# A change to a kernel

A Trainium2 kernel in raw Bass. Each change is traced through the code before it is run; then its result is given, and at the end why.

## The inputs

From the reference program:

~~~python
kernel_name = 'mk_adj_resnorm_d2_adj_512_050c91'
_drawn_inputs = setup_inputs
def setup_inputs(seed: int = 0):
    np.random.seed(seed)
    _w = jnp.asarray
    def _rec_inputs():
        import jax
        import jax.numpy as jnp
        _gk = jax.random.key(seed)
        x = -0.0002928 + 1 * jax.random.normal(jax.random.fold_in(_gk, 1), (3327, 512), jnp.float32)
        _a = jax.random.bernoulli(jax.random.fold_in(_gk, 2), 0.00961827, (3327, 3327))
        _af = _a.astype(jnp.float32)
        adj = _af
        return x, adj
    x, adj = _rec_inputs()
    def _L0_gnn_setup():
        import jax, jax.numpy as jnp
        import numpy as np
        N = 8192
        D = 512
        L = 2
        NEG_SLOPE = 0.01
        def _gat_layer(x, W, adj):
            proj = x @ W
            Wh, Ws = jnp.split(proj, 2, axis=-1)
            scores = Wh @ Ws.T
            a = jax.nn.softmax(scores, axis=-1) * adj
            out = a @ Wh
            out = out + x
            return jax.nn.leaky_relu(out, NEG_SLOPE)
        key = jax.random.key(seed)
        k1, k2, k3 = jax.random.split(key, 3)
        inputs = jax.random.normal(k1, (N, D), dtype=jnp.float32)
        adj = jax.random.randint(k2, (N, N), 0, 2).astype(jnp.float32)
        W_stack = jax.random.normal(k3, (L, D, 2 * D), dtype=jnp.float32) * (1.0 / np.sqrt(D))
        return {'inputs': inputs, 'adj': adj, 'W_stack': W_stack}
    _L0_gnn_all = _L0_gnn_setup()
    _L0_gnn_in = {k: v for k, v in _L0_gnn_all.items() if k in ('W_stack', )}
    del _L0_gnn_all
    def _L1_gnn_setup():
        import jax, jax.numpy as jnp
        import numpy as np
        def _bin_sign(v):
            return jnp.sign(v)
        def _bin_sign_z(v):
            return jnp.maximum(jnp.sign(v), 0.0)
        key = jax.random.key(seed)
        k1, k2, k3 = jax.random.split(key, 3)
        N, D_IN, D_OUT = (8192, 512, 512)
        x = jax.random.normal(k1, (N, D_IN), dtype=jnp.float32)
        support = jax.random.uniform(k2, (N, N), dtype=jnp.float32)
        weight = jax.random.normal(k3, (D_OUT, D_IN), dtype=jnp.float32)
        return {'x': x, 'support': support, 'weight': weight}
    _L1_gnn_all = _L1_gnn_setup()
    _L1_gnn_in = {k: v for k, v in _L1_gnn_all.items() if k in ('weight', )}
    del _L1_gnn_all
    return {
        "x": x,
        "adj": adj,
        "L0_gnn_W_stack": _L0_gnn_in["W_stack"],
        "L1_gnn_weight": _L1_gnn_in["weight"],
    }
def setup_inputs(seed=0):
    import zlib
    import numpy as np
    out = dict(_drawn_inputs(seed))
    spreads = {}
    factors = {}
    for name, (base, spread) in spreads.items():
        noise = np.random.default_rng([zlib.crc32(name.encode()), seed]).standard_normal(out[name].shape)
        drawn = base * np.exp(spread * noise) if base else spread * noise
        out[name] = jnp.asarray(drawn.astype(out[name].dtype))
    for name, factor in factors.items():
        out[name] = (out[name] * factor).astype(out[name].dtype)
    return out
~~~

## The kernel

This version passes the check below. Parts that the changes do not touch are left out, as marked.

~~~python
import math
from contextlib import ExitStack
import concourse.bass as bass
from concourse import mybir
from concourse.alu_op_type import AluOpType as ALU
ACT = mybir.ActivationFunctionType
F32 = mybir.dt.float32
F32R = mybir.dt.float32r
F16 = mybir.dt.float16
BF16 = mybir.dt.bfloat16
U16 = mybir.dt.uint16
U32 = mybir.dt.uint32
AX_X = mybir.AxisListType.X
REDUCE_MAX = bass.bass_isa.ReduceOp.max
P = 128
HI, LO = 0, 1
# ... lines 17 to 20 left out
TOP = 2.0 ** 14
VALUE_TOP = 2.0 ** 12
LOWEST = -3.0e38
LEAST_BOUND = 1e-15
LOW_BITS = 0xFFFF
EXPONENT_BITS = 0x7F800000
# ... lines 27 to 60 left out
    def link(self, instruction):
        self.done += 1
        instruction.then_inc(self.sem, 1)
        self.engine.wait_ge(self.sem, self.base + self.done)
def build(nc, N, x, adj, adj_t, w_stack, weight, out):
    NP, D = x.shape
    T = NP // P
    DC = D // P
    J = T // 2
    LAYERS = w_stack.shape[0]
    assert T == 4 * WIDE + 2 and D == BANK
    with ExitStack() as whole:
        def sem(name):
            return whole.enter_context(nc.semaphore(name))
        def keep(name, shape, dt):
            return whole.enter_context(nc.sbuf_tensor(name, shape, dt))
        kept = {
            "scales": keep("scales", [P, LAYERS, 8], F32),
# ... lines 79 to 98 stand in the diff
        sems["probs_ready"] = [[sem(f"probs_ready{b}{u}") for u in (0, 1)] for b in range(LAG)]
        dram = {
            "out": out, "x_first": x, "adj": adj, "adj_t": adj_t, "w_stack": w_stack, "weight": weight,
# ... lines 102 to 108 left out
        with ExitStack() as s:
            values_at = ceil_div(nc.sbuf_base, 32) * 32
            held = {
                "values": s.enter_context(nc.sbuf_tensor("values", [P, T, 2, D], F16)),
                "keys_t": s.enter_context(nc.sbuf_tensor("keys_t", [P, 2, 7, 2, 2 * WIDE * P], F16)),
# ... lines 114 to 116 left out
            def small(name, shape, dt):
                return s.enter_context(nc.sbuf_tensor(name, shape, dt))
            def at(offset, name, shape, dt):
                return nc.alloc_sbuf_tensor_at(name, shape, dt, offset=ARENA + offset)
            projects = [project(nc, sems, layer, dram, kept, held, small, at, T, DC, D) for layer in range(LAYERS)]
            held["products_r"] = nc.alloc_sbuf_tensor_at("products_r", [P, T, D], F32R, offset=values_at)
            signs = {}
            binary = binary_layer(nc, sem, sems, LAYERS, dram, kept, held, small, at, signs, T, DC, D)
            attends = [attend(nc, sems, layer, LAYERS, dram, kept, held, small, at, projects[layer],
# ... lines 126 to 128 left out
            with nc.Block() as block:
# ... lines 130 to 152 left out
                @block.tensor
                def _(pe):
                    for layer in range(LAYERS):
# ... lines 156 to 162 stand in the diff
WIDE = 6
LAG = 3
RING, X_RING, FILL = 4, 3, 5
# ... lines 166 to 173 left out
    return sum(len(cast_steps(layer, pair, layers, pairs)) for pair in range(pairs))
# ... lines 175 to 178 left out
    AT_X16, AT_X_T, AT_KB, AT_KB + 8192, AT_KB + 14336, AT_VB, AT_KEY_ROWS, AT_KEY_ROWS + 4096)
AT_PEAKS = AT_KEY_ROWS + 6144
AT_LAST_KEYS, AT_LAST_SUMS = AT_W16 + 8192, AT_W16 + 12288
# ... lines 182 to 188 stand in the diff
    x_in = dram["x_first"] if layer == 0 else dram["x_mid"]
    (w_loaded, w_seen, w_peak, w_peak_all, w_scale_ready, w_hi, w_split, squared, norm_peak, norm_all,
     row_scale_ready, evict_ready) = (
        sems[n] for n in ("w_loaded", "w_seen", "w_peak", "w_peak_all", "w_scale_ready", "w_hi", "w_split", "squared",
                          "norm_peak", "norm_all", "row_scale_ready", "evict_ready"))
    x_loaded, x_turned = sems["x_loaded"], sems["x_turned"]
    x_hi, x_lo, rows_made, rows_copied, keys_summed, queries_begun, queries_summed = (
        sems[n] for n in ("x_hi", "x_lo", "rows_made", "rows_copied", "keys_summed", "queries_begun",
                          "queries_summed"))
    keys_hi, keys_lo, values_hi, values_lo, sums_hi, sums_lo = (
        sems[n] for n in ("keys_hi", "keys_lo", "values_hi", "values_lo", "sums_hi", "sums_lo"))
    keys_turned, sums_stored = sems["keys_turned"], sems["sums_stored"]
    mixed, accumulated, scores_read, stored, adj_checked, masked = (
        sems[n] for n in ("mixed", "accumulated", "scores_read", "stored", "adj_checked", "masked"))
    W2 = w_stack.shape[2]
    H = D // 2
    J = T // 2
    PIECES = W2 * DC // D
    FIRST = 4
    LOADS_AHEAD = 11
    first_pair, first_tile = layer * J, layer * T
# ... lines 210 to 212 left out
    w16 = at(AT_W16, f"w16_p{layer}", [P, 2, DC, W2], F16)
    x16 = at(AT_X16, f"x16_p{layer}", [P, X_RING, 2, D], F16)
    x_t = at(AT_X_T, f"x_t_p{layer}", [P, RING, 2 * DC, P], F16)
# ... lines 216 to 220 left out
    last_key_rows = at(AT_LAST_KEYS, f"last_key_rows_p{layer}", [P, 2, 4 * H], F16)
    last_sum_rows = at(AT_LAST_SUMS, f"last_sum_rows_p{layer}", [P, 2, 4 * H], F16)
    x_t_last = keys_last[:].rearrange("p h c n -> p (h c n)").rearrange("p (t k n) -> p t k n", t=2, k=2 * DC)
# ... lines 224 to 229 stand in the diff
    pairs_in = x_in.rearrange("(j two p) d -> j p two d", p=P, two=2)
    if layer == 0:
        w_raw = keys_t[:].rearrange("p h b c n -> p (h b c n)")[:, 0:2 * DC * W2].bitcast(F32)
        w_raw = w_raw.rearrange("p (c n) -> p c n", n=W2)
    else:
        peak_row, w_peak_out, w_peak_in = dram["peak_row"], sems["w_peak_out"], sems["w_peak_in"]
        w_peaks = at(AT_PEAKS, f"w_peaks_p{layer}", [P, P], F32)
        w_piece = at(AT_W_PIECE, f"w_piece_p{layer}", [P, D], F32)
    chain = Chain(None, sems["project_chain"][layer])
    def landed_turn(t):
        g = first_tile + t
        return 16 * (g // RING + 1)
    def turn_sem(t):
        return x_turned[(first_tile + t) % RING]
    def load_sem(i):
        return x_loaded[(first_pair + i) % RING]
    def landed_load(i):
        return 16 * ((first_pair + i) // RING + 1)
    def piece_sem(n):
        return w_loaded[n % DC]
    def landed_piece(n):
        return 16 * (n // DC + 2)
    def piece_of(k):
        return k // 2, slice(k % 2 * D, (k % 2 + 1) * D)
# ... lines 254 to 260 stand in the diff
    def see_piece(dve, k):
# ... lines 262 to 275 stand in the diff
        for half in (HI, LO):
            sp.wait_ge(keys_turned[half], 16 * layer * (J - 1))
        sp.dma_start(w_peaks[:], peak_row.partition_broadcast(P)).then_inc(w_peak_in, 16)
# ... lines 279 to 297 stand in the diff
        c, cols = piece_of(k)
        dve.wait_ge(w_hi, 2 * DC + k + 1)
        dve.scalar_tensor_tensor(out=w16[:, LO, c, cols], in0=w_piece[:], scalar=scales[:, W_SCALE:W_SCALE + 1],
                                 in1=w16[:, HI, c, cols], op0=ALU.mult, op1=ALU.subtract).then_inc(w_split, 1)
    def top_over_root(dve, out, squared_norms, spare):
        bits = spare.bitcast(U32)
        chain.link(dve.tensor_scalar(spare, squared_norms, LEAST_BOUND * LEAST_BOUND, None, ALU.max))
        chain.link(dve.tensor_scalar(bits, bits, 24, None, ALU.logical_shift_right))
        chain.link(dve.tensor_scalar(bits, bits, -1.0, TOP_OVER_ROOT, ALU.mult, ALU.add))
        return dve.tensor_scalar(out.bitcast(U32), bits, 23, None, ALU.logical_shift_left)
    def scale_rows(dve, tiles):
        top_over_root(dve, row_scale[:, tiles], norms2[:, tiles], roots[:, 0, tiles]).then_inc(row_scale_ready, 1)
    def scale_early_rows(dve):
        scale_rows(dve, slice(0, early))
    def scale_layer(dve):
# ... lines 313 to 318 stand in the diff
        chain.link(dve.tensor_scalar(facts[:, 7:8], facts[:, 7:8], VALUE_TOP / TOP / math.sqrt(D), None, ALU.mult))
        chain.link(dve.tensor_tensor(scales[:, SCALE:SCALE + 1].bitcast(U32), facts[:, 7:8].bitcast(U32),
                                     exponent[:, 0:1], ALU.bitwise_and))
        chain.link(dve.reciprocal(facts[:, 8:9], scales[:, W_SCALE:W_SCALE + 1]))
# ... lines 323 to 329 stand in the diff
        chain.link(dve.tensor_scalar(scales[:, NEG_INV2:NEG_INV2 + 1],
                                     scales[:, KEY_SCALE_INV2:KEY_SCALE_INV2 + 1], -1.0, None, ALU.mult))
        chain.link(dve.tensor_scalar(scales[:, OUT_SCALE:OUT_SCALE + 1], facts[:, 10:11],
                                     1.0 / PROB_SCALE, None, ALU.mult))
# ... lines 334 to 345 left out
    def turned(t):
        return x_t_last[:, t - T + 2] if t >= T - 2 else x_t[:, t % RING]
    def keys_made(i):
        return kb[:, 0, 0:4] if i == last_pair else kb[:, i % 2, B11:]
    def cols_of(side):
        return slice(D, 2 * D) if side == 0 else slice(0, D)
    def row_bank(t, side):
        i, two = t // 2, t % 2
        return p_rows[:, 3 + 4 * side if i == last_pair else 4 * (i % 2) + 2 * two + side]
    def load_x(sp, i):
        if first_pair + i >= RING:
# ... lines 357 to 360 left out
            for u in (0, 1):
                sp.wait_ge(stored[u], 16 * (first_pair - J + i + 1))
        sp.dma_start(x_rows[:, 2 * i:2 * i + 2], pairs_in[i]).then_inc(load_sem(i), 16)
# ... lines 364 to 370 stand in the diff
        t = max(t for t in range(T) if t % X_RING == r)
        engine.wait_ge(turn_sem(t), landed_turn(t))
    def turn_keys(sp, i):
        if i < J - 1:
            for half, done in ((HI, keys_hi), (LO, keys_lo)):
                sp.wait_ge(done, first_pair + i + 1)
                sp.dma_start_transpose(
                    keys_t[:, half, :, :, i * P:(i + 1) * P].rearrange("p b c n -> p (b c) n"),
                    key_rows[:, half]).then_inc(keys_turned[half], 16)
        else:
            sp.wait_ge(rows_made, 2 * (first_tile + T))
            for half, done in ((HI, keys_hi), (LO, keys_lo)):
                sp.wait_ge(done, first_pair + i + 1)
                for two in (0, 1):
                    sp.dma_start_transpose(
                        keys_last[:, half, :, two * P:(two + 1) * P],
                        last_key_rows[:, half, two * D:(two + 1) * D]).then_inc(keys_turned[half], 16)
# ... lines 388 to 392 left out
    def x_hi_half(act, t):
        if t >= X_RING:
            act.wait_ge(turn_sem(t - X_RING), landed_turn(t - X_RING))
# ... lines 396 to 398 left out
        act.wait_ge(row_scale_ready, row_scales(t))
        act.wait_ge(load_sem(t // 2), landed_load(t // 2))
        act.activation(x16[:, t % X_RING, HI], x_rows[:, t], ACT.Copy,
                       scale=row_scale[:, t:t + 1]).then_inc(x_hi, 1)
    def x_lo_half(dve, t):
        dve.wait_ge(row_scale_ready, row_scales(t))
        dve.wait_ge(x_hi, first_tile + t + 1)
        dve.scalar_tensor_tensor(out=x16[:, t % X_RING, LO], in0=x_rows[:, t],
                                 scalar=row_scale[:, t:t + 1], in1=x16[:, t % X_RING, HI],
                                 op0=ALU.mult, op1=ALU.subtract).then_inc(x_lo, 1)
    def values_hi_half(act, i):
        act.wait_ge(x_lo, first_tile + 2 * i + 2)
        act.wait_ge(rows_copied, 4 * (first_pair + i + 1))
        act.activation(values[:, 2 * i:2 * i + 2, HI], va[i % 2][:].rearrange("p (t b) n -> p t (b n)", t=2),
                       ACT.Copy).then_inc(values_hi, 1)
    def values_lo_half(dve, i):
        dve.wait_ge(values_hi, first_pair + i + 1)
        dve.tensor_tensor(values[:, 2 * i:2 * i + 2, LO], va[i % 2][:].rearrange("p (t b) n -> p t (b n)", t=2),
                          values[:, 2 * i:2 * i + 2, HI], ALU.subtract).then_inc(values_lo, 1)
    def keys_hi_half(act, i):
        act.wait_ge(rows_copied, 4 * (first_pair + i) + 3)
# ... lines 420 to 422 left out
        if 1 <= i < last_pair:
            act.wait_ge(keys_turned[HI], 16 * (layer * (J + 1) + i))
            act.wait_ge(keys_lo, first_pair + i)
        act.activation(rows_of_keys(i)[:, HI, 0:used * H], keys_made(i).rearrange("p b n -> p (b n)"),
                       ACT.Copy).then_inc(keys_hi, 1)
    def keys_lo_half(dve, i):
        used = 4 if i == J - 1 else 7
        dve.wait_ge(keys_hi, first_pair + i + 1)
        if 1 <= i < last_pair:
            dve.wait_ge(keys_turned[LO], 16 * (layer * (J + 1) + i))
        dve.tensor_tensor(rows_of_keys(i)[:, LO, 0:used * H], keys_made(i).rearrange("p b n -> p (b n)"),
                          rows_of_keys(i)[:, HI, 0:used * H], ALU.subtract).then_inc(keys_lo, 1)
    def sums_hi_half(act, i):
# ... lines 436 to 439 left out
        act.activation(rows_of_sums(i)[:, HI], query_sums(i),
                       ACT.Copy).then_inc(sums_hi, 1)
    def sums_lo_half(dve, i):
        dve.wait_ge(sums_hi, first_pair + i + 1)
        dve.tensor_tensor(rows_of_sums(i)[:, LO], query_sums(i),
                          rows_of_sums(i)[:, HI], ALU.subtract).then_inc(sums_lo, 1)
    def begin_query_sums(dve, i):
        a = va[i % 2]
        dve.wait_ge(rows_copied, 4 * (first_pair + i + 1))
# ... lines 449 to 454 left out
    def end_query_sums(pool, i):
# ... lines 456 to 459 left out
            pool.wait_ge(sums_lo, first_pair + i)
        pool.tensor_tensor(query_sum(i, S2), query_sum(i, S1), a[:, A11], ALU.subtract).then_inc(queries_summed, 1)
        pool.wait_ge(queries_summed, done + 1)
# ... lines 463 to 469 stand in the diff
                act.wait_ge(keys_lo, first_pair + i - 1)
            into = kb[:, i % 2, B11:B22] if two == 0 else kb[:, i % 2, B12:B22 + 1:3]
            if i == last_pair:
                into = kb[:, 0, 2 * two:2 * two + 2]
        else:
            if i >= 2:
                act.wait_ge(queries_begun, 2 * (first_pair + i - 1))
                act.wait_ge(queries_summed, 2 * (first_pair + i - 1))
                act.wait_ge(values_lo, first_pair + i - 1)
            elif i == 0 and layer > 0:
# ... lines 480 to 486 stand in the diff
            pe.wait_ge(turn_sem(t), landed_turn(t))
            pe.wait_ge(rows_copied, 4 * (first_pair + last_pair - 1 + side) if t == T - 2
                       else 4 * (first_pair + last_pair) + 1 + side)
        for n, (xh, wh) in enumerate(((HI, HI), (HI, LO), (LO, HI))):
            last = pe.matmul(row_bank(t, side), turned(t)[:, xh * DC + c, :], w16[:, wh, c, cols_of(side)],
                             start=(c == 0 and n == 0), stop=(c == DC - 1 and n == 2))
        if c == DC - 1:
            last.then_inc(rows_made, 1)
# ... lines 495 to 502 stand in the diff
            turn_x(sp, 1)
            for i in range(3, LOADS_AHEAD):
# ... lines 505 to 509 left out
        for i in range(J):
            if 2 * i >= RING:
# ... lines 512 to 529 left out
    def pool_program(pool):
        def sum_keys(i):
            b = kb[:, i % 2]
            pool.wait_ge(rows_copied, 4 * (first_pair + i) + 3)
# ... lines 534 to 537 left out
            pool.tensor_tensor(b[:, T3], b[:, B22], b[:, B12], ALU.subtract).then_inc(keys_summed, 1)
            pool.wait_ge(keys_summed, done + 1)
            pool.tensor_tensor(b[:, T2], b[:, B22], b[:, T1], ALU.subtract).then_inc(keys_summed, 1)
# ... lines 541 to 547 stand in the diff
            sum_keys(i)
            end_query_sums(pool, i)
# ... lines 550 to 558 stand in the diff
            if n >= 8:
                act.wait_ge(squared, n - 7)
            act.activation(squares[:, n % 8], x_rows[:, t], ACT.Square,
                           accum_out=norms2[:, t:t + 1]).then_inc(squared, 1)
        if layer == 0:
            square_rows(0)
            square_rows(1)
            x_hi_half(act, 0)
# ... lines 567 to 576 stand in the diff
            x_hi_half(act, 3)
            for t in range(FIRST + 2, T, 2):
                square_rows(t)
            x_hi_half(act, 4)
        act.wait_ge(evict_ready, layer + 1)
# ... lines 582 to 590 left out
    def dve_program(dve):
        chain.engine = dve
        def square_rows(t):
            dve.wait_ge(load_sem(t // 2), landed_load(t // 2))
            chain.link(dve.tensor_tensor_reduce(dumped, x_rows[:, t], x_rows[:, t], 1.0, 0.0,
                                                ALU.mult, ALU.add, norms2[:, t:t + 1]))
        def lo_w(c, side):
# ... lines 598 to 625 stand in the diff
            for t in range(FIRST + 3, T, 2):
                square_rows(t)
            dve.wait_ge(squared, FIRST + (T - FIRST) // 2)
# ... lines 629 to 638 left out
    def pe_program(pe):
        def make_rows(t, side):
            i, two = t // 2, t % 2
            if i >= 2:
                pe.wait_ge(rows_copied, 4 * (first_pair + i - 2) + 2 * two + side + 1)
            elif layer > 0 and (two, side) == (1, 1):
                pe.wait_ge(accumulated, earlier_units - 1 + i)
# ... lines 646 to 652 stand in the diff
                for n, (xh, wh) in enumerate(((HI, HI), (HI, LO), (LO, HI))):
                    last = pe.matmul(out, x_t[:, t % RING, xh * DC + c, :], w16[:, wh, c, cols],
                                     start=(c == 0 and n == 0), stop=(c == DC - 1 and n == 2))
# ... lines 656 to 662 stand in the diff
    return {"pool": pool_program, "act": act_program, "dve": dve_program, "pe": pe_program, "sp": sp_program,
            "sp_tail": sp_tail, "turn_last_keys": turn_last_keys, "store_last_sums": store_last_sums,
            "sum_last_queries": sum_last_queries, "last_rows": last_rows, "copy_rows": copy_rows,
# ... lines 666 to 668 left out
            "load_piece": load_piece, "see_piece": see_piece, "peak_of_pieces": peak_of_pieces,
            "send_w_peak": send_w_peak, "fetch_w_peaks": fetch_w_peaks, "join_w_peaks": join_w_peaks, "scale_w": scale_w, "piece_hi": piece_hi, "piece_lo": piece_lo,
            "scale_early_rows": scale_early_rows, "load_x": load_x, "turn_x": turn_x, "x_hi_half": x_hi_half,
            "x_lo_half": x_lo_half, "pieces": PIECES, "chain": chain}
SET_A, SET_B, SET_E = 0, 1, 2
def attend(nc, sems, layer, layers, dram, kept, held, small, at, now, ahead, binary, signs, N, T, DC, D):
    norms2, var_eps, adj_low = (kept[n] for n in ("norms2", "var_eps", "adj_low"))
    scales = kept["scales"][:, layer]
# ... lines 677 to 682 left out
    (products_made, scores_copied, scores_read, shift_ready, drop_ready, drop_done, exp_done, masked, probs_hi,
     probs_split, mixed, accumulated, x_used, rows_done, adj_checked, pad_zeroed) = (
        sems[n] for n in ("products_made", "scores_copied", "scores_read", "shift_ready", "drop_ready", "drop_done",
                          "exp_done", "masked", "probs_hi", "probs_split", "mixed", "accumulated", "x_used",
                          "rows_done", "adj_checked", "pad_zeroed"))
    q_ready, adj_loaded, probs_ready = sems["q_ready"], sems["adj_loaded"], sems["probs_ready"]
    row_loaded, first_loaded, stored = (sems[n] for n in ("row_loaded", "first_loaded", "stored"))
    rows_made, rows_copied, queries_summed, keys_lo, values_lo, sums_lo, keys_turned, sums_stored = (
        sems[n] for n in ("rows_made", "rows_copied", "queries_summed", "keys_lo", "values_lo", "sums_lo",
                          "keys_turned", "sums_stored"))
    own, adj_cast = sems["attend_chain"][layer], sems["adj_cast"]
    products_stored = sems["products_stored"]
    if last_layer:
        weight_loaded, negative_made, signs_made, signs_turned = (
            sems[n] for n in ("weight_loaded", "negative_made", "signs_made", "signs_turned"))
        above, bits_turned, sign_products, products_kept = (
            sems[n] for n in ("above", "bits_turned", "sign_products", "products_kept"))
# ... lines 700 to 705 left out
    passes = ((HI, HI), (HI, LO), (LO, HI))
    pieces = ahead["pieces"] if ahead else 0
    piece_windows = {}
    for n in range(2 * pieces):
        piece_windows[STEPS * (1 + n // 2 + n // pieces) + (1, 4)[n % 2]] = n
# ... lines 711 to 771 left out
    peaks = small(f"peaks_a{layer}", [P, 2, 2, 3], F32)
    shift = small(f"shift_a{layer}", [P, 2, 2], F32)
    drop = small(f"drop_a{layer}", [P, 2, 2], F32)
    factor = small(f"factor_a{layer}", [P, LAG + 1, 2], F32)
    sums = small(f"sums_a{layer}", [P, LAG + 1, 2], F32)
    total = small(f"total_a{layer}", [P, 2], F32)
    r = small(f"r_a{layer}", [P, 4], F32)
    stats = small(f"stats_a{layer}", [P, 8], F32)
    waited = small(f"waited_a{layer}", [P, 1], F32)
    def slot(w):
        return (first_window + w) % 2
    def bank(w, name):
# ... lines 784 to 794 left out
    def turn_queries(sp, i, n):
# ... lines 796 to 805 left out
        rows, into = (
# ... lines 807 to 809 left out
        sp.dma_start_transpose(into, rows).then_inc(q_ready[b][n], 16)
    def turn_first_queries(sp, n):
        turn_queries(sp, 0, n)
    def sp_program(sp):
        def load_adj(w, u):
# ... lines 815 to 823 left out
            sp.dma_start(adj_rows[:, n % ADJ_RING, 0:width(w)],
                         adj[t * P:(t + 1) * P, at_col:at_col + width(w)]).then_inc(adj_loaded[n % ADJ_RING], 16)
# ... lines 826 to 835 left out
        def load_x(i):
# ... lines 837 to 839 left out
            for u in (0, 1):
# ... lines 841 to 845 left out
                sp.dma_start(x_rows[:, u], x_in[t * P:(t + 1) * P, :]).then_inc(row_loaded[u], 16)
# ... lines 847 to 865 left out
        for w in range(windows + STEPS + 2):
# ... lines 867 to 874 left out
            if ahead and piece_windows.get(w - 3, -1) == pieces - 1:
                ahead["send_w_peak"](sp)
            if ahead and piece_windows.get(w - 5, -1) == pieces - 1:
# ... lines 878 to 882 left out
            if w == 3:
                now["turn_last_keys"](sp)
                if last_layer:
                    sp.wait_ge(rows_made, 2 * T * layers)
# ... lines 887 to 923 left out
            else:
                for t, u in late_tiles(w, 4, 5):
                    store(t)
                if 0 <= w - windows < RING:
# ... lines 928 to 948 left out
    def pe_program(pe):
        def strassen(w, name, q_block, k_block, first):
            cols = slice(step_of(w) * 2 * P, (step_of(w) + 1) * 2 * P)
            for c in range(2):
                for n, (qh, kh) in enumerate(passes):
                    last = pe.matmul(bank(w, name), queries(pair_of(w), q_block, qh, c),
                                     keys_t[:, kh, k_block, c, cols],
# ... lines 956 to 958 left out
        def plain(w, name, u):
            for c in range(DC):
                for n, (qh, kh) in enumerate(passes):
                    last = pe.matmul(bank(w, name), queries(pair_of(w), (A11, A12, A21, A22)[2 * u + c // 2], qh, c % 2),
# ... lines 963 to 965 left out
        def mix(w, u, piece):
# ... lines 967 to 972 left out
            if piece == 0:
                if w >= 1:
                    pe.wait_ge(accumulated, through(w - 1, u))
                else:
                    pe.wait_ge(rows_copied, 4 * (first_pair + J) - 1 + u)
# ... lines 978 to 990 left out
        def keys_there(w):
            if pair_of(w) == 0:
                for half in (HI, LO):
                    pe.wait_ge(keys_turned[half], 16 * (layer * (J + 1) + (2 * step_of(w) + 2 if wide(w) else J + 1)))
        def rows_gone(w):
            if w < 2:
                pe.wait_ge(rows_copied, 4 * (first_pair + J - 2 + w))
# ... lines 998 to 1049 left out
    def act_program(act):
        def copy_scores(w, n):
# ... lines 1052 to 1057 left out
            act.activation(quarter(w, u, odd), as_quarter(bank(w, SET_A)), ACT.Copy).then_inc(scores_copied, 1)
        def exps(w):
# ... lines 1060 to 1062 left out
            for u in (0, 1):
                piece = row[:, slot(w), u, 0:valid(w)]
                act.activation(piece, piece, ACT.Exp, bias=shift[:, slot(w), u:u + 1],
                               scale=scales[:, KEY_SCALE_INV2:KEY_SCALE_INV2 + 1],
# ... lines 1067 to 1070 left out
        def halve(w, u):
# ... lines 1072 to 1078 left out
            act.activation(halves[:, n % HALF_RING, 0:width(w)], row[:, slot(w), u, 0:width(w)],
                           ACT.Copy, scale=PROB_SCALE).then_inc(probs_hi, 1)
        def keep_product(t):
            act.wait_ge(sign_products, t + 1)
            if t < binary["made_here"]:
                act.wait_ge(stored[t % 2], 16 * (first_pair + t // 2 + 1))
                act.activation(product_rows[:, t % 2], out_bank(1), ACT.Copy).then_inc(products_kept, 1)
            else:
                act.wait_ge(products_made, products_before(windows - STEPS + 2))
                act.activation(binary["home"](t), sign_bank(t).rearrange("p (two n) -> p two n", two=2),
                               ACT.Copy).then_inc(products_kept, 1)
        for w in range(windows + STEPS + 2):
# ... lines 1091 to 1117 left out
            if ahead and w == STEPS:
                for half in (HI, LO):
                    act.wait_ge(keys_turned[half], 16 * (layer + 1) * (J + 1))
                act.wait_ge(sums_stored, 16 * (first_pair + J))
            if ahead and pieces <= piece_windows.get(w - 1, -1):
                ahead["piece_hi"](act, piece_windows[w - 1] - pieces)
            if ahead and 0 <= w - windows < FILL:
                ahead["x_hi_half"](act, w - windows)
    def pool_program(pool):
        casts = sum(casts_of(before, layers, J) for before in range(layer))
        for w in range(windows):
# ... lines 1129 to 1132 left out
            for u in (0, 1):
                n = unit(w, u)
                pool.wait_ge(adj_loaded[n % ADJ_RING], 16 * (n // ADJ_RING + 1))
                pool.wait_ge(exp_done, n + 1)
                piece = row[:, slot(w), u, 0:width(w)]
                pool.tensor_tensor(piece, piece, adj_rows[:, n % ADJ_RING, 0:width(w)],
                                   ALU.mult).then_inc(masked, 1)
# ... lines 1140 to 1147 left out
    def dve_program(dve):
        chain = Chain(dve, own)
        if ahead:
            ahead["chain"].engine = dve
        def read_sum(w, u, odd, name):
            dve.tensor_tensor_reduce(quarter(w, u, odd), quarter(w, u, odd), as_quarter(bank(w, name)),
# ... lines 1154 to 1163 left out
        def read_rest(w):
            if wide(w):
                dve.wait_ge(products_made, products_before(w) + 6)
                dve.tensor_scalar(quarter(w, 1, 0), as_quarter(bank(w, SET_A)), 1.0, LOWEST, ALU.mult, ALU.max,
# ... lines 1168 to 1170 left out
            else:
                for u, name in ((0, SET_A), (1, SET_B)):
                    dve.wait_ge(products_made, products_before(w) + u + 1)
                    dve.tensor_scalar(row[:, slot(w), u, 0:valid(w)], bank(w, name)[:, 0:valid(w)],
                                      1.0, LOWEST, ALU.mult, ALU.max,
# ... lines 1176 to 1178 left out
        def make_shift(w):
# ... lines 1180 to 1182 left out
            chain.link(dve.reduce_max(peaks[:, 1 - b, :, 2], peaks[:, b, :, among], AX_X))
            dve.tensor_scalar(shift[:, b], peaks[:, 1 - b, :, 2], scales[:, NEG_INV2:NEG_INV2 + 1], None,
                              ALU.mult).then_inc(shift_ready, 1)
# ... lines 1186 to 1188 left out
        def split(w, u):
# ... lines 1190 to 1192 left out
            dve.scalar_tensor_tensor(out=half[:, width(w):2 * width(w)], in0=row[:, slot(w), u, 0:width(w)],
                                     scalar=PROB_SCALE, in1=half[:, 0:width(w)],
                                     op0=ALU.mult, op1=ALU.subtract).then_inc(probs_split, 1)
# ... lines 1196 to 1203 left out
        def accumulate(w, u):
            dve.wait_ge(mixed, through(w, u))
            if w == 0:
                for half in (HI, LO):
                    dve.wait_ge(keys_turned[half], 16 * (layer * (J + 1) + J - 1))
            if step_of(w) == 0:
                dve.tensor_copy(acc[:, u], out_bank(u)).then_inc(accumulated, 1)
            else:
                dve.wait_ge(accumulated, through(w - 1, u))
                dve.scalar_tensor_tensor(out=acc[:, u], in0=acc[:, u], scalar=factor[:, sum_slot(w), u:u + 1],
                                         in1=out_bank(u), op0=ALU.mult, op1=ALU.add).then_inc(accumulated, 1)
        def add_rows(i):
# ... lines 1216 to 1218 left out
            for u in (0, 1):
                dve.wait_ge(row_loaded[u], 16 * (first_pair + i + 1))
# ... lines 1221 to 1223 left out
                dve.scalar_tensor_tensor(out=work[:, u], in0=acc[:, u], scalar=r[:, 2 + u:3 + u],
                                         in1=x_rows[:, u], op0=ALU.mult, op1=ALU.add).then_inc(x_used, 1)
        def make_y(i, u):
# ... lines 1227 to 1230 left out
            if not last_layer:
                dve.scalar_tensor_tensor(out=y, in0=y, scalar=SLOPE, in1=y,
                                         op0=ALU.mult, op1=ALU.max).then_inc(rows_done, 1)
# ... lines 1234 to 1251 left out
        def check_adj(w, u):
            n = unit(w, u)
            dve.wait_ge(adj_loaded[n % ADJ_RING], 16 * (n // ADJ_RING + 1))
            words = adj_rows[:, n % ADJ_RING, 0:width(w)].bitcast(U16).rearrange("p (c two) -> p two c", two=2)
            dve.reduce_max(adj_low[:, n:n + 1], words[:, 0], AX_X).then_inc(adj_checked, 1)
        def make_signs(q):
            cols = slice(q * D, (q + 1) * D)
            dve.wait_ge(weight_loaded, 16)
            for half in (HI, LO):
                dve.wait_ge(keys_turned[half], 16 * layers * (J + 1))
            dve.tensor_scalar(negative[:, cols], weight_rows[:, cols], 0.0, None, ALU.is_lt).then_inc(negative_made, 1)
# ... lines 1263 to 1327 left out
def binary_layer(nc, sem, sems, layers, dram, kept, held, small, at, signs, T, DC, D):
# ... lines 1329 to 1331 left out
    above, products_made, products_kept, scores_read, accumulated, stored, products_stored, adj_cast, keys_turned = (
        sems[n] for n in ("above", "products_made", "products_kept", "scores_read", "accumulated", "stored",
# ... lines 1334 to 1337 left out
    (roots, rstd_made, low_bits_found, low_bits_gathered, low_bits_max,
     low_bits_ready, adj_hi_made, adj_lo_made, sums_done, var_made, std_made,
     rows_done, own, products_wide, adj_loaded, half_summed, end_chain, end_half_done) = (sem(f"{n}_b") for n in names)
# ... lines 1341 to 1359 left out
    waited = small("waited_b", [P, 1], F32)
# ... lines 1361 to 1398 left out
    def find_low_bits(dve):
        dve.reduce_max(flag[:, 0:1], adj_low[:], AX_X).then_inc(low_bits_found, 1)
# ... lines 1401 to 1405 left out
    def note_low_bits(dve):
        dve.wait_ge(low_bits_gathered, 16)
        dve.reduce_max(flag[0:1, 1:2], low_row[0:1], AX_X).then_inc(low_bits_max, 1)
# ... lines 1409 to 1415 left out
    def sp_program(sp):
        def split_tiles():
            sp.wait_ge(rows_done, T)
            for t, b in row_tiles(sp, T):
                if from_tile(t, 1):
                    sp.wait_ge(adj_lo_made, t)
                sp.dma_start(adj_raw[:], adj_t[bass.ds(t * P, P), :]).then_inc(adj_loaded, 16)
# ... lines 1423 to 1480 left out
    def act_program(act):
# ... lines 1482 to 1487 left out
        def copy_hi(t):
            act.wait_ge(adj_loaded, 16 * (t + 1))
            if from_tile(t, 1):
                act.wait_ge(sums_done, T + t)
            act.activation(adj_hi[:], adj_raw[:], ACT.Copy).then_inc(adj_hi_made, 1)
# ... lines 1493 to 1514 left out
        act.activation(root[:], var_eps[:], ACT.Sqrt).then_inc(roots, 1)
# ... lines 1516 to 1520 left out
    def dve_program(dve):
# ... lines 1522 to 1524 left out
        chain = Chain(dve, own, LINKS)
        def finish_tile(t, b, bank, done):
# ... lines 1527 to 1541 left out
            dve.tensor_scalar(y_rows[:, b], work[:, b], stats[:, b, 6:7], std[:, b, 2:3],
                              ALU.subtract, ALU.mult).then_inc(rows_done, 1)
            assert chain.done == LINKS
        def finish_end(t, b):
# ... lines 1546 to 1560 left out
            for side, done in ((0, end_half_done), (1, rows_done)):
                dve.tensor_scalar(y_rows[:, b, parts[side]], work[:, b, parts[side]], stats[:, b, 6:7], std[:, b, 2:3],
                                  ALU.subtract, ALU.mult).then_inc(done, 1)
# ... lines 1564 to 1575 left out
        dve.wait_ge(roots, 1)
        dve.reciprocal(rstd[:], root[:]).then_inc(rstd_made, 1)
# ... lines 1578 to 1612 left out
~~~

## The check

Each version is built for the chip and then run in the instruction-level simulator with its race detector on. The run must end, and the outputs must be finite and agree with the reference within bounds. A version can fail by a data race, a semaphore race, a deadlock, NaN or inf, wrong values, a read of memory that it has not written, or a refusal by the build. The simulator fills memory that was never written with NaN and refuses most reads of bytes that still belong to an earlier tile.

## Change 1, to the kernel above

~~~diff
--- before.py
+++ after.py
@@ -79,20 +79,21 @@
             "norms2": keep("norms2", [P, T], F32),
             "row_scale": keep("row_scale", [P, T], F32),
             "evict": keep("evict", [P, T], F32),
+            "evict_values": keep("evict_values", [P, T], F32),
             "var_eps": keep("var_eps", [P, T], F32),
             "adj_low": keep("adj_low", [P, 2 * J * STEPS], F32),
         }
         sems = {name: sem(name) for name in (
             "w_seen", "w_peak", "w_peak_out", "w_peak_in", "w_peak_all", "w_scale_ready", "w_hi", "w_split", "squared",
             "norm_peak",
-            "norm_all", "row_scale_ready", "evict_ready", "x_hi", "x_lo", "rows_made", "rows_copied",
+            "norm_all", "row_scale_ready", "evict_ready", "values_evict_ready", "x_hi", "x_lo", "rows_made", "rows_copied",
             "keys_summed", "queries_begun", "queries_summed", "keys_hi", "keys_lo", "values_hi", "values_lo",
             "sums_hi", "sums_lo", "sums_stored", "products_made", "scores_copied", "scores_read", "shift_ready", "drop_ready", "drop_done",
             "exp_done", "masked", "probs_hi", "probs_split", "mixed", "accumulated", "x_used", "rows_done",
             "adj_checked", "pad_zeroed", "weight_loaded", "negative_made", "signs_made", "signs_turned",
             "above", "bits_turned", "sign_products", "products_kept")}
         sems.update({name: [sem(f"{name}{r}") for r in range(count)] for name, count in (
-            ("w_loaded", 4), ("x_loaded", 4), ("x_turned", 4), ("keys_turned", 2), ("adj_loaded", 3), ("row_loaded", 2),
+            ("w_loaded", 4), ("values_w_loaded", 4), ("x_loaded", 4), ("x_turned", 4), ("keys_turned", 2), ("adj_loaded", 3), ("row_loaded", 2),
             ("first_loaded", 2), ("stored", 2), ("products_stored", 2),
             ("project_chain", LAYERS), ("attend_chain", LAYERS), ("adj_cast", LAYERS))})
         sems["q_ready"] = [[sem(f"q_ready{b}{n}") for n in range(3)] for b in (0, 1)]
@@ -156,7 +157,7 @@
                         projects[layer]["pe"](pe)
                         attends[layer]["pe"](pe)
                     binary["pe"](pe)
-SCALE, KEY_SCALE_INV2, NEG_INV2, OUT_SCALE, W_SCALE = 0, 1, 2, 3, 4
+SCALE, KEY_SCALE_INV2, NEG_INV2, OUT_SCALE, W_SCALE, W_SCALE_VALUES = 0, 1, 2, 3, 4, 5
 B12, B11, B21, B22, T1, T2, T3, T4 = range(8)
 A11, A12, A21, A22, S1, S2, S3, S4 = range(8)
 STEPS = 7
@@ -182,7 +183,8 @@
 AT_WEIGHT, AT_NEGATIVE, AT_SIGNS = AT_W16, AT_W16 + 8192, AT_W16 + 12288
 AT_SIGNS_T, AT_BITS, AT_BITS_T, AT_WORK = AT_W16, AT_W16 + 4096, AT_W16 + 5120, AT_W16 + 8192
 def project(nc, sems, layer, dram, kept, held, small, at, T, DC, D):
-    norms2, row_scale, evict = (kept[n] for n in ("norms2", "row_scale", "evict"))
+    norms2, row_scale = (kept[n] for n in ("norms2", "row_scale"))
+    evict = (kept["evict"], kept["evict_values"] if layer == 0 else kept["evict"])
     scales = kept["scales"][:, layer]
     values, keys_t, keys_last, p_rows = (held[n] for n in ("values", "keys_t", "keys_last", "banks"))
     w_stack, s_rows = dram["w_stack"], dram["s_rows"]
@@ -224,6 +226,8 @@
     squares = kb[:].rearrange("p e (s b) n -> p (e s) (b n)", b=2)
     dumped = va[1][:, 0:2].rearrange("p b n -> p (b n)")
     facts = small(f"facts_p{layer}", [P, 24], F32)
+    side_facts = small(f"side_facts_p{layer}", [P, 2, 8], F32) if layer == 0 else None
+    values_evict_ready, values_w_loaded = sems["values_evict_ready"], sems["values_w_loaded"]
     roots = small(f"roots_p{layer}", [P, 2, T], F32)
     exponent = small(f"exponent_p{layer}", [P, T], U32)
     x_rows = values[:].bitcast(F32).rearrange("p t h d -> p t (h d)")
@@ -254,7 +258,7 @@
     def load_piece(sp, n):
         c, cols = piece_of(n % PIECES)
         if 1 <= n <= PIECES:
-            sp.wait_ge(w_seen, DC + n)
+            sp.wait_ge(w_seen, 2 * DC + n)
         elif n > PIECES:
             sp.wait_ge(w_split, 2 * DC + n - PIECES)
         sp.dma_start(w_piece[:], w_stack[layer, c * P:(c + 1) * P, cols]).then_inc(piece_sem(n), 16)
@@ -262,14 +266,17 @@
         dve.wait_ge(piece_sem(k), landed_piece(k))
         dve.reduce_max(facts[:, 12 + k:13 + k], w_piece[:], AX_X, apply_absolute_value=True).then_inc(w_seen, 1)
     def peak_of_pieces(dve):
-        pieces = DC if layer == 0 else PIECES
-        dve.wait_ge(w_seen, pieces if layer == 0 else DC + pieces)
-        dve.reduce_max(facts[:, 0:1], facts[:, 12:12 + pieces], AX_X).then_inc(w_peak, 1)
-    def spread_w_peak(pool):
-        pool.wait_ge(w_peak, layer + 1)
-        pool.partition_all_reduce(facts[:, 1:2], facts[:, 0:1], P, REDUCE_MAX).then_inc(w_peak_all, 1)
+        dve.wait_ge(w_seen, 2 * DC + PIECES)
+        dve.reduce_max(facts[:, 0:1], facts[:, 12:12 + PIECES], AX_X).then_inc(w_peak, 1)
+    def peak_of_side(dve, side):
+        dve.wait_ge(w_seen, DC * (side + 1))
+        dve.reduce_max(side_facts[:, side, 0:1], facts[:, 12 + DC * side:12 + DC * (side + 1)], AX_X).then_inc(w_peak, 1)
+    def spread_w_peak(pool, side):
+        pool.wait_ge(w_peak, side + 1)
+        pool.partition_all_reduce(side_facts[:, side, 1:2], side_facts[:, side, 0:1], P,
+                                  REDUCE_MAX).then_inc(w_peak_all, 1)
     def send_w_peak(sp):
-        sp.wait_ge(w_peak, layer + 1)
+        sp.wait_ge(w_peak, 3)
         sp.dma_start(peak_row[:], facts[:, 0:1]).then_inc(w_peak_out, 16)
     def fetch_w_peaks(sp):
         sp.wait_ge(w_peak_out, 16)
@@ -279,19 +286,32 @@
     def join_w_peaks(dve):
         dve.wait_ge(w_peak_in, 16)
         dve.reduce_max(facts[:, 1:2], w_peaks[:], AX_X).then_inc(w_peak_all, 1)
+    def w_scale(side):
+        return scales[:, W_SCALE:W_SCALE + 1] if side == 0 else scales[:, W_SCALE_VALUES:W_SCALE_VALUES + 1]
+    def scale_side(dve, side):
+        if side == 0:
+            chain.link(dve.memset(exponent[:], EXPONENT_BITS))
+        own = side_facts[:, side]
+        dve.wait_ge(w_peak_all, side + 1)
+        chain.link(dve.tensor_scalar(own[:, 2:3], own[:, 1:2], LEAST_BOUND, None, ALU.max))
+        chain.link(dve.reciprocal(own[:, 3:4], own[:, 2:3]))
+        chain.link(dve.tensor_scalar(own[:, 4:5], own[:, 3:4], TOP, None, ALU.mult))
+        dve.tensor_tensor(w_scale(side).bitcast(U32), own[:, 4:5].bitcast(U32),
+                          exponent[:, 0:1], ALU.bitwise_and).then_inc(w_scale_ready, 1)
+        dve.wait_ge(w_scale_ready, side + 1)
     def scale_w(dve):
         chain.link(dve.memset(exponent[:], EXPONENT_BITS))
-        dve.wait_ge(w_peak_all, layer + 1)
+        dve.wait_ge(w_peak_all, 3)
         chain.link(dve.tensor_scalar(facts[:, 2:3], facts[:, 1:2], LEAST_BOUND, None, ALU.max))
         chain.link(dve.reciprocal(facts[:, 3:4], facts[:, 2:3]))
         chain.link(dve.tensor_scalar(facts[:, 4:5], facts[:, 3:4], TOP, None, ALU.mult))
         dve.tensor_tensor(scales[:, W_SCALE:W_SCALE + 1].bitcast(U32), facts[:, 4:5].bitcast(U32),
                           exponent[:, 0:1], ALU.bitwise_and).then_inc(w_scale_ready, 1)
-        dve.wait_ge(w_scale_ready, layer + 1)
+        dve.wait_ge(w_scale_ready, 3)
     def piece_hi(act, k):
         c, cols = piece_of(k)
         act.wait_ge(piece_sem(PIECES + k), landed_piece(PIECES + k))
-        act.wait_ge(w_scale_ready, layer + 1)
+        act.wait_ge(w_scale_ready, 3)
         act.activation(w16[:, HI, c, cols], w_piece[:], ACT.Copy,
                        scale=scales[:, W_SCALE:W_SCALE + 1]).then_inc(w_hi, 1)
     def piece_lo(dve, k):
@@ -313,6 +333,9 @@
         dve.reduce_max(facts[:, 5:6], norms2[:], AX_X).then_inc(norm_peak, 1)
         if layer == 0:
             x_lo_half(dve, 4)
+        if layer == 0:
+            chain.link(dve.tensor_tensor(facts[:, 3:4], side_facts[:, 0, 3:4], side_facts[:, 1, 3:4], ALU.min))
+            chain.link(dve.reciprocal(facts[:, 21:22], w_scale(1)))
         dve.wait_ge(norm_all, layer + 1)
         chain.link(top_over_root(dve, facts[:, 11:12], facts[:, 6:7], facts[:, 20:21]))
         chain.link(dve.tensor_tensor(facts[:, 7:8], facts[:, 11:12], facts[:, 3:4], ALU.mult))
@@ -323,7 +346,10 @@
         chain.link(dve.tensor_tensor(facts[:, 9:10], facts[:, 8:9], scales[:, SCALE:SCALE + 1], ALU.mult))
         dve.wait_ge(row_scale_ready, row_scales(T - 1))
         chain.link(dve.reciprocal(roots[:, 1], row_scale[:]))
-        dve.tensor_scalar(evict[:], roots[:, 1], facts[:, 9:10], None, ALU.mult).then_inc(evict_ready, 1)
+        dve.tensor_scalar(evict[0][:], roots[:, 1], facts[:, 9:10], None, ALU.mult).then_inc(evict_ready, 1)
+        if layer == 0:
+            chain.link(dve.tensor_tensor(facts[:, 22:23], facts[:, 21:22], scales[:, SCALE:SCALE + 1], ALU.mult))
+            dve.tensor_scalar(evict[1][:], roots[:, 1], facts[:, 22:23], None, ALU.mult).then_inc(values_evict_ready, 1)
         chain.link(dve.reciprocal(facts[:, 10:11], scales[:, SCALE:SCALE + 1]))
         chain.link(dve.tensor_tensor(scales[:, KEY_SCALE_INV2:KEY_SCALE_INV2 + 1],
                                      facts[:, 10:11], facts[:, 10:11], ALU.mult))
@@ -364,7 +390,7 @@
     def turn_x(sp, t):
         sp.wait_ge(x_lo, first_tile + t + 1)
         if t >= RING:
-            sp.wait_ge(rows_made, 2 * (first_tile + t - RING + 1))
+            sp.wait_ge(rows_made, 4 if layer == 0 and t == RING else 2 * (first_tile + t - RING + 1))
         sp.dma_start_transpose(turned(t),
                                x16[:, t % X_RING].rearrange("p h d -> p (h d)")).then_inc(turn_sem(t), 16)
     def x_turned_of_slot(engine, r):
@@ -463,7 +489,7 @@
         pool.tensor_tensor(query_sum(i, S4), a[:, A12], query_sum(i, S2), ALU.subtract).then_inc(queries_summed, 1)
     def copy_rows(act, t, side):
         i, two = t // 2, t % 2
-        act.wait_ge(rows_made, 2 * (first_tile + t) + side + 1)
+        act.wait_ge(rows_made, 4 if layer == 0 and i == 0 else 2 * (first_tile + t) + side + 1)
         bank = row_bank(t, side).rearrange("p (b n) -> p b n", n=H)
         if side == 0:
             if i >= 2:
@@ -480,7 +506,9 @@
                 for u in (0, 1):
                     act.wait_ge(stored[u], 16 * first_pair)
             into = va[i % 2][:, 2 * two:2 * two + 2]
-        act.activation(into, bank, ACT.Copy, scale=evict[:, t:t + 1]).then_inc(rows_copied, 1)
+        if layer == 0 and (t, side) == (0, 1):
+            act.wait_ge(values_evict_ready, 1)
+        act.activation(into, bank, ACT.Copy, scale=evict[side][:, t:t + 1]).then_inc(rows_copied, 1)
     def last_rows(pe, k):
         t, side, c = T - 2 + k // 8, k // 4 % 2, k % 4
         if c == 0:
@@ -495,8 +523,11 @@
     def sp_program(sp, turn_first_queries):
         if layer == 0:
             load_x(sp, 0)
-            for c in range(DC):
-                sp.dma_start(w_raw[:, c], w_stack[layer, c * P:(c + 1) * P, :]).then_inc(w_loaded[c], 16)
+            for side in (0, 1):
+                for c in range(DC):
+                    sp.dma_start(w_raw[:, c, cols_of(side)],
+                                 w_stack[layer, c * P:(c + 1) * P, cols_of(side)]).then_inc(
+                                     (w_loaded, values_w_loaded)[side][c], 16)
             load_x(sp, 1)
             turn_x(sp, 0)
             load_x(sp, 2)
@@ -541,7 +572,8 @@
             pool.wait_ge(keys_summed, done + 3)
             pool.tensor_tensor(b[:, T4], b[:, B21], b[:, T2], ALU.subtract).then_inc(keys_summed, 1)
         if layer == 0:
-            spread_w_peak(pool)
+            spread_w_peak(pool, 0)
+            spread_w_peak(pool, 1)
         pool.wait_ge(norm_peak, layer + 1)
         pool.partition_all_reduce(facts[:, 6:7], facts[:, 5:6], P, REDUCE_MAX).then_inc(norm_all, 1)
         for i in range(last_pair):
@@ -550,9 +582,9 @@
     def sum_last_queries(pool):
         end_query_sums(pool, last_pair)
     def act_program(act):
-        def halve_w(c, cols):
-            act.activation(w16[:, HI, c, cols], w_raw[:, c, cols], ACT.Copy,
-                           scale=scales[:, W_SCALE:W_SCALE + 1]).then_inc(w_hi, 1)
+        def halve_w(c, side):
+            cols = cols_of(side)
+            act.activation(w16[:, HI, c, cols], w_raw[:, c, cols], ACT.Copy, scale=w_scale(side)).then_inc(w_hi, 1)
         def square_rows(t):
             n = t if t < FIRST else FIRST + (t - FIRST) // 2
             act.wait_ge(load_sem(t // 2), landed_load(t // 2))
@@ -567,10 +599,10 @@
             x_hi_half(act, 1)
             square_rows(2)
             square_rows(3)
-            act.wait_ge(w_scale_ready, layer + 1)
             for side in (0, 1):
+                act.wait_ge(w_scale_ready, side + 1)
                 for c in range(DC):
-                    halve_w(c, cols_of(side))
+                    halve_w(c, side)
                 if side == 0:
                     x_hi_half(act, 2)
             square_rows(FIRST)
@@ -598,28 +630,31 @@
             cols = cols_of(side)
             dve.wait_ge(w_hi, DC * side + c + 1)
             dve.scalar_tensor_tensor(out=w16[:, LO, c, cols], in0=w_raw[:, c, cols],
-                                     scalar=scales[:, W_SCALE:W_SCALE + 1], in1=w16[:, HI, c, cols],
+                                     scalar=w_scale(side), in1=w16[:, HI, c, cols],
                                      op0=ALU.mult, op1=ALU.subtract).then_inc(w_split, 1)
-        def see_w(c):
-            dve.wait_ge(w_loaded[c], 16)
-            dve.reduce_max(facts[:, 12 + c:13 + c], w_raw[:, c], AX_X,
+        def see_w(c, side):
+            dve.wait_ge((w_loaded, values_w_loaded)[side][c], 16)
+            dve.reduce_max(facts[:, 12 + DC * side + c:13 + DC * side + c], w_raw[:, c, cols_of(side)], AX_X,
                            apply_absolute_value=True).then_inc(w_seen, 1)
         if layer == 0:
             dve.wait_ge(squared, 2)
             scale_rows(dve, slice(0, 2))
-            see_w(0)
+            see_w(0, 0)
             x_lo_half(dve, 0)
-            see_w(1)
-            see_w(2)
-            see_w(3)
-            peak_of_pieces(dve)
+            for c in range(1, DC):
+                see_w(c, 0)
+            peak_of_side(dve, 0)
             x_lo_half(dve, 1)
-            scale_w(dve)
+            scale_side(dve, 0)
+            for c in range(DC):
+                see_w(c, 1)
+                lo_w(c, 0)
+            peak_of_side(dve, 1)
             dve.wait_ge(squared, FIRST)
             scale_rows(dve, slice(2, FIRST))
-            for side in (0, 1):
-                for c in range(DC):
-                    lo_w(c, side)
+            scale_side(dve, 1)
+            for c in range(DC):
+                lo_w(c, 1)
             x_lo_half(dve, 2)
             square_rows(FIRST + 1)
             x_lo_half(dve, 3)
@@ -646,7 +681,7 @@
             out = row_bank(t, side)
             cols = cols_of(side)
             for c in range(DC):
-                if t == 0 and layer == 0:
+                if t < 2 and layer == 0:
                     pe.wait_ge(w_split, DC * side + c + 1)
                 elif t == 0 and side == 0:
                     pe.wait_ge(w_split, 2 * DC + PIECES)
@@ -656,7 +691,12 @@
             last.then_inc(rows_made, 1)
         if layer > 0:
             pe.wait_ge(scores_read, first_pair * (4 * WIDE + 2))
-        for t in range(T - 2):
+        if layer == 0:
+            for side in (0, 1):
+                for t in (0, 1):
+                    pe.wait_ge(turn_sem(t), landed_turn(t))
+                    make_rows(t, side)
+        for t in range(0 if layer else 2, T - 2):
             pe.wait_ge(turn_sem(t), landed_turn(t))
             make_rows(t, 0)
             make_rows(t, 1)
~~~

### Trace

1. Hunks in order.
- Allocations: `evict_values` [P, T]; semaphores `values_evict_ready` and `values_w_loaded` (4).
- Scale columns: `W_SCALE_VALUES = 5`.
- `project` head: `evict` becomes a pair, different per side only in layer 0; `side_facts` [P, 2, 8].
- `load_piece`, `peak_of_pieces`, `send_w_peak`: new counts on `w_seen` and `w_peak`.
- `peak_of_side`, `spread_w_peak(pool, side)`, `w_scale`, `scale_side`: per-side peak and scale.
- `scale_w`, `piece_hi`: layer-1 counts become 3.
- `scale_layer`: min of reciprocals, `facts` 21 and 22, second eviction vector.
- `turn_x`, `copy_rows`: `rows_made` targets of 4 for the first pair.
- SP: eight half-row weight loads. Pool: two spreads. ACT and DVE: per-side order. PE: tiles 0 and 1 run key side first, then value side.

2. Shapes. x is padded to T = 4*6+2 = 26 tiles, DC = 4, W2 = 1024, PIECES = 1024*4/512 = 8, and FIRST = 4. Side 0 is columns 512:1024, side 1 is 0:512.

3. Loads. Each `w_raw[:, c, cols_of(side)]` gets its own semaphore, `w_loaded[c]` or `values_w_loaded[c]`, and 16. `see_w(c, side)` waits for that one. Does layer 1 still count right on `w_loaded`? `landed_piece(n)` is 16*(n//4+2), so piece 0 waits for 32: 16 from layer 0's key load plus 16 of its own. The value loads do not touch `w_loaded`, so the base stays 16. Closed.

4. `w_seen`. Layer 0 now adds 4+4 = 8, on DVE. `load_piece` for n = 1 waits for 2*DC+1 = 9, the first see of layer 1; n = 8 waits for 16. `peak_of_pieces` waits for 16 before reading `facts` 12:20. Layer 0 writes columns 12..15 and 16..19, and `peak_of_side` waits for 4 and 8 before reading its four. `facts` has 24 columns; 20 is the spare of `top_over_root`, 21 and 22 are new. No overlap in the printed lines.

5. `w_peak`, `w_peak_all`, `w_scale_ready`. DVE raises `w_peak` to 1, 2 in layer 0 and 3 in layer 1; Pool waits for 1 and 2, SP for 3. `w_peak_all` goes 1, 2 by Pool, 3 by DVE in `join_w_peaks`. Could the increments of two engines meet one wait? The third follows `w_peak_in`, which follows `w_peak` 3, and DVE reaches that only after it waited for `w_peak_all` 2 in `scale_side(dve, 1)`. The order is fixed. `w_scale_ready` is DVE's alone: 1, 2, 3, and `scale_w` and `piece_hi` ask for 3.

6. Do the two Pool reductions run into each other? The second waits for `w_peak` 2, which DVE raises after `scale_side(dve, 0)` has waited for `w_peak_all` 1. So the first has completed. That matters, since the Trainium skill's GPSIMD page says consecutive Pool instructions are not a barrier between its cores; here a completion semaphore stands between.

7. Same-engine reads on DVE. The Trainium skill's VectorE page says the pipeline drain does not make a same-engine read-after-write safe. In `scale_side`, columns 2, 3, 4 are each linked (increment and wait) before the next reads them; `exponent` is filled by a linked memset for side 0 and unchanged for side 1. The last write increments `w_scale_ready` and DVE waits for it. In `scale_layer`, `facts` 3, 21 and 22 are linked before their readers, `SCALE` is linked before its use, and `roots[:, 1]` is linked before both eviction writes. No gap.

8. Startup cycle. ACT: squares 0, 1; x_hi 0, 1; squares 2, 3 (`squared` 4); waits `w_scale_ready` 1; halves side 0 (`w_hi` 1..4); x_hi 2; waits 2; halves side 1 (5..8). DVE: scale rows 0:2, see key pieces with x_lo 0 between, peak 0, x_lo 1, scale side 0, then `see_w(c, 1)` and `lo_w(c, 0)` needing `w_hi` c+1, peak 1, `squared` 4, scale rows 2:4, scale side 1, `lo_w(c, 1)` needing 5..8. Can ACT's `x_hi_half(act, 2)`, which waits for the second row scale, stop this? DVE reaches that scale needing only `w_hi` 4, already raised before x_hi 2, and loads that SP issues without waiting on DVE: `load_x(sp, 1)` precedes `turn_x(sp, 0)`. Both sides advance; no cycle.

9. Does ACT read value columns of `w_raw` before they land? Its wait for `w_scale_ready` 2 follows DVE's waits on all four `values_w_loaded`. For side 0 the same holds with `w_loaded`. Ordered.

10. PE order. New sequence (0,0), (1,0), (0,1), (1,1) makes `rows_made` 1..4. Banks from `4 * (i % 2) + 2 * two + side` are 0, 2, 1, 3: distinct, each group complete before the next. `if t < 2 and layer == 0` waits `w_split` DC*side+c+1, matching DVE's order side 0 then side 1. Both turns are waited for in each pass. Tile 2 starts on banks 4 and 5 with all of `w_split` seen.

11. Consumers of `rows_made`. Tile 0's slot in `x_t` is reused by tile 4: the old target 2 would now mean only both key sides; the change asks 4. Tile 5 asks 2*(5-4+1) = 4, also past (1,1). Tile 6 asks 6, which is tile 2. `copy_rows` asks 4 for all of i = 0; tile 2 side 0 asks 5, its own. PE raises 4 needing only turns 0 and 1 and `w_split` 8, so ACT's wait cannot hold PE. `rows_copied` is still incremented in ACT's call order, so PE's waits at tile 4 keep their meaning on the printed lines.

12. Eviction. ACT waits `values_evict_ready` at (0, 1) before its first value copy; later ones follow on the same in-order queue. DVE writes it right after `evict_ready` with nothing from ACT in between. Layer 1 uses `kept["evict"]` for both, and its one scale. No unwritten read.

13. Numbers. Value rows carry row_scale * Wv; `evict[1]` is SCALE/(row_scale * Wv), giving SCALE * Wh. Keys give SCALE * Ws likewise. `facts` 3 is the min of the two reciprocals, hence the reciprocal of the larger peak, as before; SCALE and `OUT_SCALE` are unchanged. The mask leaves powers of two, so no rounding is added.

14. Space. Growth is 26*4 = 104 bytes plus 64 for `side_facts`. `ARENA` and part of the allocations are left out, so no total can be formed. Semaphores grow by five; the printed lists hold about a hundred of the 256 on the core, of which some are reserved. Operand kinds match those already used.

15. Weighing. Every changed count agrees with its increments and no read precedes its write. The riskiest new access is tile 4's transpose over tile 0's slot, closed by `4 if layer == 0 and t == RING`. What remains is the unprinted arena bound. The forecast is a pass.

Verdict before the run: it passes the check (chance of passing: 88 in 100).

### Result

The version passed the check. It also gave the right result on a Trainium2 chip.

## Why change 1 passed

A near version failed with a semaphore race:

~~~text
SemaphoreRace: DVE (I-9752) waits for semaphore $152 w_loaded0 >= 16, which can be met by SP (I-109) (incremented it to 16) and also by SP (I-113) (incremented it to 32): on hardware the wait may pass after either.
~~~

From that version to this one:

~~~diff
--- before.py
+++ after.py
@@ -94,5 +94,5 @@
             "above", "bits_turned", "sign_products", "products_kept")}
         sems.update({name: [sem(f"{name}{r}") for r in range(count)] for name, count in (
-            ("w_loaded", 4), ("x_loaded", 4), ("x_turned", 4), ("keys_turned", 2), ("adj_loaded", 3), ("row_loaded", 2),
+            ("w_loaded", 4), ("values_w_loaded", 4), ("x_loaded", 4), ("x_turned", 4), ("keys_turned", 2), ("adj_loaded", 3), ("row_loaded", 2),
             ("first_loaded", 2), ("stored", 2), ("products_stored", 2),
             ("project_chain", LAYERS), ("attend_chain", LAYERS), ("adj_cast", LAYERS))})
@@ -228,5 +228,5 @@
     facts = small(f"facts_p{layer}", [P, 24], F32)
     side_facts = small(f"side_facts_p{layer}", [P, 2, 8], F32) if layer == 0 else None
-    values_evict_ready = sems["values_evict_ready"]
+    values_evict_ready, values_w_loaded = sems["values_evict_ready"], sems["values_w_loaded"]
     roots = small(f"roots_p{layer}", [P, 2, T], F32)
     exponent = small(f"exponent_p{layer}", [P, T], U32)
@@ -253,5 +253,5 @@
         return w_loaded[n % DC]
     def landed_piece(n):
-        return 16 * (n // DC + 3)
+        return 16 * (n // DC + 2)
     def piece_of(k):
         return k // 2, slice(k % 2 * D, (k % 2 + 1) * D)
@@ -527,5 +527,6 @@
                 for c in range(DC):
                     sp.dma_start(w_raw[:, c, cols_of(side)],
-                                 w_stack[layer, c * P:(c + 1) * P, cols_of(side)]).then_inc(w_loaded[c], 16)
+                                 w_stack[layer, c * P:(c + 1) * P, cols_of(side)]).then_inc(
+                                     (w_loaded, values_w_loaded)[side][c], 16)
             load_x(sp, 1)
             turn_x(sp, 0)
@@ -633,5 +634,5 @@
                                      op0=ALU.mult, op1=ALU.subtract).then_inc(w_split, 1)
         def see_w(c, side):
-            dve.wait_ge(w_loaded[c], 16 * (side + 1))
+            dve.wait_ge((w_loaded, values_w_loaded)[side][c], 16)
             dve.reduce_max(facts[:, 12 + DC * side + c:13 + DC * side + c], w_raw[:, c, cols_of(side)], AX_X,
                            apply_absolute_value=True).then_inc(w_seen, 1)
~~~

The change splits each weight row's load in two, so SP issues eight transfers back to back with no wait between them. The easiest place to break is the semaphore that tells DVE which half has landed.

The near version used `.then_inc(w_loaded[c], 16)` for both halves and waited with `dve.wait_ge(w_loaded[c], 16 * (side + 1))`. The message names a DVE wait for `w_loaded0 >= 16` that I-109 (to 16) and I-113 (to 32) can both meet. These are likely the key-half and value-half loads of c = 0, four instructions apart as the loop over four `c` gives, and the wait is likely `see_w(0, 0)`.

The rule is the checker's: for loads that add 16 each, as here, an increment that a wait does not count must be ordered after the wait or after the increments that the wait counts. The Trainium skill's DMA page gives the hardware side: two transfers in flight on one semaphore can fill the count with a mix of engine completions before the first has fully landed. A stale weight half read on a chip is therefore possible there (not run).

This version uses `(w_loaded, values_w_loaded)[side][c]` in both the load and the wait. Each semaphore then carries one load in layer 0, and 16 can only mean that half. `landed_piece` goes back to `n // DC + 2`, since `w_loaded` again enters layer 1 at 16.

The trace in hindsight. The forecast was right. Step 3 decided it: each half has "its own semaphore", with `w_loaded` still at 16 before layer 1. It did not test what sharing would do, and step 15 ranked the `x_t` slot reuse as riskier.

Step 8 is false in "needing only `w_hi` 4": before `scale_rows(dve, slice(2, FIRST))` DVE also waits for `x_hi` 1 and 2, `w_peak_all` 1 and `squared` 4. ACT issues the `x_hi` and `squared` work before its first weight wait, and Pool needs only `w_peak` 1, so no cycle follows.

Steps 8, 11 and 12 lean partly on left-out lines (`row_scales`, ACT's copy order). The result settles those and the space doubt of step 14.

To carry over. When a change splits one DMA into several issued without a wait between them, check that every load on a completion wait's semaphore is either counted by the wait or ordered after the wait or after the loads it counts, and recompute later targets that count from that semaphore's base.
